# A change to a kernel

A Trainium2 kernel in raw Bass. Each change is traced through the code before it is run; then its result is given, and at the end why.

## The inputs

From the reference program:

~~~python
kernel_name = 'mk_early_fusion_d1_tok_img1024_r4_9fe0ab'
~~~

The reference program's inputs, by name, type and shape:

~~~text
x: float32 [64, 3, 224, 224]
txt: float32 [64, 32, 256]
L0_tok_W_embed: float32 [768, 256]
L0_tok_b_embed: float32 [256]
L0_tok_pos_embed: float32 [1, 196, 256]
L0_attn_Wq: float32 [256, 256]
L0_attn_Wk: float32 [256, 256]
L0_attn_Wv: float32 [256, 256]
L0_attn_Wo: float32 [256, 256]
L0_attn_bo: float32 [256]
L0_ffn_w_up: float32 [1024, 256]
L0_ffn_w_down: float32 [256, 1024]
~~~

## The kernel

This version passes the check below. Parts that the changes do not touch are left out, as marked.

~~~python
from contextlib import ExitStack
import numpy as np
import concourse.bass as bass
from concourse import mybir
ALU = mybir.AluOpType
ACT = mybir.ActivationFunctionType
AX = mybir.AxisListType
F32 = mybir.dt.float32
F32R = mybir.dt.float32r
F16 = mybir.dt.float16
BF16 = mybir.dt.bfloat16
B, C, SIDE, PATCH = 64, 3, 224, 16
# ... lines 13 to 16 left out
R = S // 2
RP1 = NPATCH - R
D, H, HD, FF = 256, 16, 16, 1024
NPAIR = B // 2
# ... lines 21 to 23 left out
PCOLS = PATCH * SIDE
NFF = FF // 128
NXG = [(0, 5), (5, 10), (10, 14)]
HS = H * S
PAD = 16
VW = 1 + 3 * HD
PARTS = [(0, 0), (0, 1), (0, 2), (1, 0), (1, 1), (2, 0)]
KS = len(PARTS) * HD
KM = KS + 3
EPS = 1e-5
# ... lines 34 to 49 stand in the diff
       "ss": 3, "dn": 3}
NDENSE = len(DENSE)
assert NDENSE % 3 == 0
def build(nc, x, txt, w_embed, b_embed, pos, wqkvo, bo, w_upT, w_downT, out):
    qk_scr = nc.dram_tensor("qk_scr", (2, 2, 2, 3, 2, 128, S), BF16, kind="Internal").ap()
    m_scr = nc.dram_tensor("m_scr", (2, 2, 48, S), BF16, kind="Internal").ap()
    with ExitStack() as ctx:
        def sb(name, shape, dt):
            return ctx.enter_context(nc.sbuf_tensor(name, shape, dt))
        def sem(name):
# ... lines 60 to 68 left out
        wup = sb("wup", [128, 2, FF], BF16)
# ... lines 70 to 97 left out
        xn = sb("xn", [R, 4 * D], F32)
# ... lines 99 to 101 left out
        nb2 = sb("nb2", [R, 4], F32)
# ... lines 103 to 105 left out
        sc2 = sb("sc2", [R, 4], F32)
# ... lines 107 to 110 left out
        acc = sb("acc", [128, T2], F32)
        accl = sb("accl", [128, T2], F16)
        ssq = sb("ssq", [R, 4, 4], F32)
        patches = g[0:PROWS].rearrange("p a b -> p (a b)")[:, 0:PCOLS].rearrange(
            "p (h n z) -> p h n z", h=2, n=NS)
        onesf = acc[:, 0:128]
        brow = xn[:, 0:D]
# ... lines 118 to 127 left out
        pe = {n: sem("pe_" + n) for n in ["pix", "emb", "ht", "xt", "qk", "v", "s", "st", "pv", "mt",
                                          "ct", "o", "x2t", "up", "ss", "dn", "init"]}
        a = {n: sem("a_" + n) for n in ["ro", "pix", "emb", "xt", "qk0", "qk1", "v0", "v1", "exp", "mt",
                                        "ct", "x2t", "gelu", "sq", "w", "xn", "xn2"]}
        v = {n: sem("v_" + n) for n in ["pix", "h", "st1", "mv1", "nb", "ve1", "ve2", "rm2", "sc2", "rms", "cx", "xt", "qkr", "vr", "v2",
                                        "max", "m0", "mr", "m1", "m2", "pl", "cu", "ct", "h2", "st2",
                                        "mv2", "nb2", "x2t", "gl", "accl", "ss", "fin", "w"]}
        p = {n: sem("p_" + n) for n in ["mask", "pl", "gl", "qk2", "bo", "rstd1", "pw2", "acc", "ss", "w"]}
        def began(pair):
            return not isinstance(pair, int) or pair >= 0
        def count(per, pair, k):
            return (min(pair, NPAIR - 1) if isinstance(pair, int) else pair) * per + k
        def apart(eng):
            eng.sem_inc(s_apart, 1)
        released = {"pix": v["pix"], "emb": a["emb"], "ht": v["h"], "xt": v["xt"], "qk": v["qkr"],
                    "v": v["vr"], "ct": v["ct"], "o": v["h2"], "x2t": v["x2t"], "up": a["gelu"],
                    "ss": v["ss"], "dn": v["fin"]}
        def live(pair):
            return not isinstance(pair, int) or 0 <= pair < NPAIR
        def emptied(pair, name, k):
            m, back = DENSE.index((name, k)) - 3, 0
            while back < 3:
# ... lines 150 to 152 left out
                if other != "spare":
# ... lines 154 to 175 left out
        def bank_of(name, k):
            return dense[:, DENSE.index((name, k)) % 3]
        def hi_view(ap2d):
            return ap2d.bitcast(BF16)[:, 1::2]
# ... lines 180 to 191 left out
        def _(sp):
# ... lines 193 to 226 left out
            def store_parts(pair, par, k):
                if live(pair):
                    sp.wait_ge(p["qk2"], count(4, pair, k + 1))
                    sp.dma_start(qk_scr[par, k % 2, k // 2].rearrange("c b f s -> f c b s"),
                                 qkp[:, k % 2].rearrange("p c (b s) -> p c b s", b=2)
                                 ).then_inc(s_qks[par][k % 2], 16)
            def store_result(pair, hs, blk):
                if live(pair):
                    sp.wait_ge(v["fin"], count(2, pair, blk + 1))
                    sp.dma_start(out[bass.ds(pair * 2, 2), blk * R:blk * R + R].rearrange("b r d -> r b d"),
                                 h[0:R, hs, 2 * D * blk:2 * D * blk + 2 * D].rearrange(
                                     "p (b d) -> p b d", b=2)).then_inc(s_out, 16)
            def step(t, hs):
                u = hs % 2
# ... lines 241 to 244 left out
                load_stacks(t - 1, 1 - u, 0, 1)
                if live(t):
                    if isinstance(t, int) and t < 4:
                        sp.wait_ge(v["w"], 11)
                        apart(sp)
                    if began(t - 4):
                        sp.wait_ge(s_out, count(32, t - 4, 32))
                    sp.dma_start(h[RP1:R, hs, 2 * D:4 * D].rearrange("p (b d) -> p b d", b=2),
                                 txt[bass.ds(t * 2, 2)].rearrange("b r d -> r b d")).then_inc(s_txt, 16)
# ... lines 254 to 265 stand in the diff
        def _(eng):
            def mm(*args, **kw):
                return nc.tensor.matmul(*args, **kw)
            def three(ps, stat, mov, start, stop):
                mm(ps, stat[0], mov[0], start=start, stop=False)
                mm(ps, stat[0], mov[1], start=False, stop=False)
                return mm(ps, stat[1], mov[0], start=False, stop=stop)
            eng.wait_ge(v["w"], 3)
            mm(dense[:, 0, 0:2], onesf, tern[:, 0:2], start=True, stop=True).then_inc(pe["init"], 1)
            eng.wait_ge(p["w"], 6)
            eng.wait_ge(v["w"], 12)
            def pixels(pair, k):
                eng.wait_ge(*emptied(pair, "pix", k))
                ps = bank_of("pix", k)
# ... lines 280 to 286 left out
            def embed(pair, m, ph):
                if ph == 0:
                    eng.wait_ge(*emptied(pair, "emb", m))
                eng.wait_ge(v["pix"], count(6, pair, 3 * ph + 3))
                o = bank_of("emb", m)[:, 0:TP].rearrange("p (b n) -> p b n", b=2)
                for c in range(C):
                    mov = [q[:, ph].rearrange("p (b c n) -> p b c n", b=2, c=C)[:, :, c] for q in pT]
                    stat = [w[:, 2 * c + ph, m * 128:m * 128 + 128] for w in we]
                    last = three(o, stat, mov, ph == 0 and c == 0, ph == 1 and c == 2)
                if ph == 1:
                    last.then_inc(pe["emb"], 1)
            def hidden_rows(pair, blk):
                eng.wait_ge(*emptied(pair, "ht", blk))
                ps = bank_of("ht", blk)
                if blk == 0:
                    eng.wait_ge(a["emb"], count(2, pair, 2))
                w = R if blk == 0 else RP1
                for b in range(2):
                    for m in range(2):
                        c0 = b * NPATCH + blk * R
                        last = nc.tensor.transpose(ps[0:w, b * D + m * 128:b * D + m * 128 + 128],
                                                   hT[:, m, c0:c0 + w], ident[:])
                last.then_inc(pe["ht"], 1)
            def to_columns(pair, name, m, src):
                eng.wait_ge(*emptied(pair, name, m))
                ps = bank_of(name, m)
# ... lines 313 to 318 left out
            def queries_keys(pair, k):
                eng.wait_ge(*emptied(pair, "qk", k))
                ps = bank_of("qk", k)
                if k == 0:
                    eng.wait_ge(v["xt"], count(2, pair, 2))
                for c in range(2):
                    last = three(ps[:, 0:T2], [w[:, k % 2, c, (k // 2) * 128:(k // 2) * 128 + 128] for w in wa],
                                 [q[:, c] for q in aT], c == 0, c == 1)
                last.then_inc(pe["qk"], 1)
            def token_product(pair, name, blk, wi):
                eng.wait_ge(*emptied(pair, name, blk))
                ps = bank_of(name, blk)
                for b in range(2):
                    for c in range(2):
                        last = three(ps[0:R, b * D:b * D + D],
                                     [q[:, c, col(blk, b):col(blk, b) + R] for q in aT],
                                     [w[:, wi, c] for w in wa], c == 0, c == 1)
                last.then_inc(pe[name], 1)
            def up(pair, m):
                eng.wait_ge(*emptied(pair, "up", m))
                ps = bank_of("up", m)
                if m == 0:
                    eng.wait_ge(v["x2t"], count(2, pair, 2))
                for c in range(2):
                    for i in range(2):
                        last = mm(ps[:, 0:T2], wup[:, c, m * 128:m * 128 + 128], xT2[i][:, c],
                                  start=(c == 0 and i == 0), stop=(c == 1 and i == 1))
                last.then_inc(pe["up"], 1)
            def sum_squares(pair):
                eng.wait_ge(*emptied(pair, "ss", 0))
                ps = bank_of("ss", 0)
                eng.wait_ge(v["accl"], count(1, pair, 1))
                for j in range(4):
                    c0 = col(j // 2, j % 2)
                    mm(ps[0:R, j:j + 1], hi_view(acc[:, c0:c0 + R]), onesb[:, 0:1], start=True, stop=False)
                    last = mm(ps[0:R, j:j + 1], accl[:, c0:c0 + R], onesb[:, 0:1], start=False, stop=True)
                last.then_inc(pe["ss"], 1)
            def down(pair, blk, part):
                if part == 0:
                    eng.wait_ge(*emptied(pair, "dn", blk))
                    if blk == 0:
                        eng.wait_ge(v["gl"], count(5, pair, 5))
                        eng.wait_ge(p["gl"], count(3, pair, 3))
                b = part // 2
                c0 = col(blk, b)
                ps = bank_of("dn", blk)[0:R, b * D:b * D + D]
                for m in range(4 * (part % 2), 4 * (part % 2) + 4):
                    mm(ps, hi_view(g[:, m, c0:c0 + R]), wdn[:, m], start=(m == 0), stop=False)
                    last = mm(ps, gl[:, m, c0:c0 + R], wdn[:, m], start=False, stop=(m == NFF - 1))
                if part == 3:
                    last.then_inc(pe["dn"], 1)
# ... lines 370 to 406 left out
            def weighted_values(pair, par, gi):
# ... lines 408 to 421 left out
                for qb in range(2):
                    for i in range(4):
                        hd = 4 * g4 + i
                        o = pvps[:, (4 * qb + i) * VW:(4 * qb + i) * VW + VW]
                        for kb in range(qb + 1):
                            c0 = i * S + qb * R if kb == 0 else 2 * T2 + i * R
                            val = vp[:, par, 2 * kb + b, hd]
                            mm(o, hi_view(P_[:, c0:c0 + 128]), val, start=(kb == 0), stop=False)
# ... lines 430 to 443 left out
            def step(t, hs):
                u = hs % 2
                A, Bm, Cc, Dd = live(t), live(t - 1), live(t - 2), live(t - 3)
                for n in range(24):
                    if Bm and n == 13:
                        maxima_rows(t - 1, 0)
                    scores_columns(t, n)
                    if Bm:
                        scores_rows(t, n)
                    if Cc and n == 0:
                        maxima_rows(t - 2, 1)
# ... lines 455 to 512 stand in the diff
            act = nc.scalar.activation
            gf = g[:].rearrange("p a b -> p (a b)")
            eng.wait_ge(s_w, 16 * 7)
            act(we[0][:].rearrange("p a b -> p (a b)"), gf[:, 0:1536], ACT.Copy).then_inc(a["w"], 1)
            act(wa[0][:].rearrange("p a b c -> p (a b c)"), gf[:, 1536:3584], ACT.Copy).then_inc(a["w"], 1)
            def reorder(pair, ph):
                if ph == 0:
                    eng.wait_ge(s_pix, count(16, pair, 16))
                    if began(pair - 4):
                        eng.wait_ge(pe["dn"], count(2, pair - 4, 2))
                    if isinstance(pair, int) and pair == 0:
                        eng.wait_ge(v["w"], 11)
                    if began(pair - 1):
                        eng.wait_ge(pe["pix"], count(6, pair - 1, 6))
                half = PCOLS // 2
                act(patches[:, ph].rearrange("p n (q w) -> p q n w", q=8),
                    pix[:, ph * half:ph * half + half].rearrange("p (q n w) -> p q n w", q=8, n=NS),
                    ACT.Copy).then_inc(a["ro"], 1)
            def pixels_hi(pair, k):
                n0, n1 = NXG[k % 3]
                eng.wait_ge(pe["pix"], count(6, pair, k + 1))
                if k == 0:
                    if began(pair - 1):
                        eng.wait_ge(pe["emb"], count(2, pair - 1, 2))
                src = bank_of("pix", k)[:, 0:(n1 - n0) * PROWS].rearrange("p (n r) -> p r n", r=PROWS)
                dst = pT[0][:, k // 3].rearrange("p (r n) -> p r n", n=NS)[:, :, n0:n1]
                act(dst, src, ACT.Copy).then_inc(a["pix"], 1)
            def hi_part(name, m, dst, pair):
                eng.wait_ge(pe[name], count(2, pair, m + 1))
                act(dst[:, m], bank_of(name, m)[:, 0:T2], ACT.Copy).then_inc(a[name], 1)
# ... lines 543 to 555 left out
            def gelu(pair, m):
                eng.wait_ge(pe["up"], count(8, pair, m + 1))
                if m == 0:
                    if began(pair - 1):
                        eng.wait_ge(pe["dn"], count(2, pair - 1, 2))
                    eng.wait_ge(pe["pix"], count(6, pair, 6))
                act(g[:, m], bank_of("up", m)[:, 0:T2], ACT.Gelu).then_inc(a["gelu"], 1)
            def square(pair, m):
                eng.wait_ge(a["gelu"], count(8, pair, m + 1))
                if m >= 2:
                    eng.wait_ge(p["acc"], count(7, pair, max(1, m - 2)))
                else:
                    if began(pair - 1):
                        eng.wait_ge(p["acc"], count(7, pair - 1, 7))
                act(sq[:, m % 2], g[:, m], ACT.Square).then_inc(a["sq"], 1)
            def part_qk(pair, u, k, i):
# ... lines 572 to 575 left out
                eng.wait_ge(pe["qk"], count(4, pair, k + 1))
# ... lines 577 to 580 left out
                act(qkp[:, k % 2, 0], bank_of("qk", k)[:, 0:T2], ACT.Copy).then_inc(a["qk0"], 1)
            def value_part(pair, u, blk, i):
                dst = vp[:, u, 2 * blk:2 * blk + 2].rearrange("p b e c -> p (b e) c")[:, :, 1 + HD * i:1 + HD * i + HD]
                if i == 0:
                    eng.wait_ge(pe["v"], count(2, pair, blk + 1))
                    if blk == 0:
                        if began(pair - 2):
                            eng.wait_ge(pe["pv"], count(8, pair - 2, 8))
                    act(dst, bank_of("v", blk)[0:R, 0:2 * D].rearrange("p (e c) -> p e c", c=HD),
                        ACT.Copy).then_inc(a["v0"], 1)
                else:
                    eng.wait_ge(v["vr"], count(2, pair, blk + 1))
                    act(dst, vr[:].rearrange("p (e c) -> p e c", c=HD), ACT.Copy).then_inc(a["v1"], 1)
            def normalized(src, dst, scale, bias, s_out_, s_bias, pair):
                eng.wait_ge(s_bias, count(1, pair, 1))
                for j in range(4):
                    act(dst[:, j * D:j * D + D], src[:, j * D:j * D + D], ACT.Identity,
                        bias=bias[:, j:j + 1], scale=scale[:, j:j + 1]).then_inc(s_out_, 1)
            def maxima(pair, b):
                eng.wait_ge(pe["mt"], count(2, pair, b + 1))
                if began(pair - 1):
                    eng.wait_ge(s_ms[b], count(16, pair - 1, 16))
                act(mT[:, b], pvps[0:48, 0:256].bitcast(BF16)[:, 0:S], ACT.Copy).then_inc(a["mt"], 1)
            reorder(0, 0)
            reorder(0, 1)
            def step(t, hs):
                u = hs % 2
                A, Bm, Cc, Dd = live(t), live(t - 1), live(t - 2), live(t - 3)
                following = A and (not isinstance(t, int) or t + 1 < NPAIR)
# ... lines 610 to 621 stand in the diff
                    if A and n - 1 in QK_AT:
                        part_qk(t, u, QK_AT[n - 1], 1)
# ... lines 624 to 646 stand in the diff
                            eng.wait_ge(pe["v"], count(2, t - 1, 2))
                        hi_part("xt", 0, aT[0], t)
                        hi_part("xt", 1, aT[0], t)
                    if A and n in QK_AT:
                        part_qk(t, u, QK_AT[n], 0)
                    if Dd:
                        for m in GELU_AT.get(n, ()):
# ... lines 654 to 672 stand in the diff
            tt, ts = nc.vector.tensor_tensor, nc.vector.tensor_scalar
            gf = g[:].rearrange("p a b -> p (a b)")
            hf, h2f = [h[:, i:i + 2].rearrange("p a b -> p (a b)") for i in (0, 2)]
            eng.memset(onesb[:], 1.0)
            for i, e in enumerate((-0.5, 0.5)):
                eng.memset(exps[:, i], e)
            for b in range(2):
                eng.memset(qst[b][:, HS:], 0.0)
                eng.memset(kst[b][:, HS:], 0.0)
# ... lines 682 to 690 left out
            ts(tern[:, 2:4], dense[:, 0, 0:2], 0.5 / (D * FF), None, ALU.mult).then_inc(v["w"], 1)
            ts(tern[:, 4:6], dense[:, 0, 0:2], -0.5 / (D * FF), None, ALU.mult).then_inc(v["w"], 1)
            eng.wait_ge(v["w"], 5)
            for i, (src, dst) in enumerate(((hf, wup[:].rearrange("p a b -> p (a b)")),
                                            (h2f, wdn[:].rearrange("p a b -> p (a b)")))):
                below = gf[:, 0:2048]
                if i == 0:
                    eng.wait_ge(a["w"], 2)
                    tt(we[1][:].rearrange("p a b -> p (a b)"), gf[:, 0:1536],
                       we[0][:].bitcast(F32).rearrange("p a b -> p (a b)"), ALU.subtract).then_inc(v["w"], 1)
                    tt(wa[1][:].rearrange("p a b c -> p (a b c)"), gf[:, 1536:3584],
                       wa[0][:].bitcast(F32).rearrange("p a b c -> p (a b c)"), ALU.subtract).then_inc(v["w"], 1)
# ... lines 703 to 705 left out
                ts(below, src, tern[:, 4 + i:5 + i], None, ALU.is_lt).then_inc(v["w"], 1)
# ... lines 707 to 710 left out
                nc.vector.scalar_tensor_tensor(out=dst, in0=src, scalar=tern[:, 2 + i:3 + i], in1=below,
                                               op0=ALU.is_gt, op1=ALU.subtract).then_inc(v["w"], 1)
            tt(posb[:], posb[:], brow.rearrange("p (o d) -> p o d", o=1).broadcast_to([R, 2, D]),
               ALU.add).then_inc(v["w"], 1)
            eng.wait_ge(v["w"], 12)
            def pixels_lo(pair, k):
                n0, n1 = NXG[k % 3]
                eng.wait_ge(a["pix"], count(6, pair, k + 1))
                src = bank_of("pix", k)[:, 0:(n1 - n0) * PROWS].rearrange("p (n r) -> p r n", r=PROWS)
                hi, lo = [q[:, k // 3].rearrange("p (r n) -> p r n", n=NS)[:, :, n0:n1] for q in
                          (pT[0][:].bitcast(F32), pT[1])]
                tt(lo, src, hi, ALU.subtract).then_inc(v["pix"], 1)
            def lo_part(name, m, hi, lo, pair):
                eng.wait_ge(a[name], count(2, pair, m + 1))
                tt(lo[:, m], bank_of(name, m)[:, 0:T2], hi[:, m], ALU.subtract).then_inc(v[name], 1)
            def remainders(pair, gi):
# ... lines 727 to 733 left out
                tt(pl[gi % 2][:, 0:2 * T2], Pb, hi_view(Pb), ALU.subtract).then_inc(v["pl"], 1)
# ... lines 735 to 745 left out
            def gelu_lo(pair, m):
                eng.wait_ge(a["gelu"], count(8, pair, m + 1))
                if m == 1:
                    if began(pair - 1):
                        eng.wait_ge(pe["dn"], count(2, pair - 1, 2))
                tt(gl[:, m], g[:, m], hi_view(g[:, m]), ALU.subtract).then_inc(v["gl"], 1)
            def residual(pair, hs, blk):
                eng.wait_ge(pe["o"], count(2, pair, blk + 1))
                if blk == 0:
                    eng.wait_ge(p["bo"], count(1, pair, 1))
                w = slice(2 * D * blk, 2 * D * blk + 2 * D)
                tt(h[0:R, hs, w], bank_of("o", blk)[0:R, 0:2 * D], h[0:R, hs, w], ALU.add).then_inc(v["h2"], 1)
# ... lines 758 to 775 left out
            def maxima_parts(pair, b):
# ... lines 777 to 779 left out
                part = [mp[:, b, :, i] for i in range(3)]
                ts(part[0], mx[:, b], -1.0, None, ALU.mult).then_inc(v["m0"], 1)
                eng.wait_ge(v["m0"], count(2, pair, b + 1))
                nc.vector.scalar_tensor_tensor(out=mr[:, b], in0=mx[:, b], scalar=-1.0, in1=part[0],
                                               op0=ALU.mult, op1=ALU.subtract).then_inc(v["mr"], 1)
                eng.wait_ge(v["mr"], count(2, pair, b + 1))
                nc.vector.tensor_copy(part[1], mr[:, b]).then_inc(v["m1"], 1)
                eng.wait_ge(v["m1"], count(2, pair, b + 1))
                tt(part[2], mr[:, b], part[1], ALU.subtract).then_inc(v["m2"], 1)
            def hidden(pair, hs, blk):
                eng.wait_ge(pe["ht"], count(2, pair, blk + 1))
# ... lines 791 to 794 left out
                tt(h[0:w, hs, 2 * D * blk:2 * D * blk + 2 * D].rearrange("p (b d) -> p b d", b=2),
                   bank_of("ht", blk)[0:w].rearrange("p (b d) -> p b d", b=2),
                   posb[0:w, blk].rearrange("p (o d) -> p o d", o=1).broadcast_to([w, 2, D]),
                   ALU.add).then_inc(v["h"], 1)
            def qk_rest(pair, k):
# ... lines 800 to 802 left out
                tt(qkr[:], bank_of("qk", k)[:, 0:T2], qkp[:, k % 2, 0], ALU.subtract).then_inc(v["qkr"], 1)
            def value_rest(pair, u, blk, i):
                dst = [vp[:, u, 2 * blk:2 * blk + 2].rearrange("p b e c -> p (b e) c")[:, :, 1 + HD * k:1 + HD * k + HD]
                       for k in range(3)]
                r3 = vr[:].rearrange("p (e c) -> p e c", c=HD)
                if i == 0:
                    eng.wait_ge(a["v0"], count(2, pair, blk + 1))
                    if blk or began(pair - 1):
                        eng.wait_ge(v["v2"], count(2, pair, blk))
                    tt(r3, bank_of("v", blk)[0:R, 0:2 * D].rearrange("p (e c) -> p e c", c=HD), dst[0],
                       ALU.subtract).then_inc(v["vr"], 1)
                else:
                    eng.wait_ge(a["v1"], count(2, pair, blk + 1))
                    tt(dst[2], r3, dst[1], ALU.subtract).then_inc(v["v2"], 1)
            def bias_of(mv, rstd, nb, s_nb):
                nc.vector.scalar_tensor_tensor(out=nb[:], in0=mv[:, :, 0:1].rearrange("p j o -> p (j o)"),
                                               scalar=-1.0, in1=rstd, op0=ALU.mult,
                                               op1=ALU.mult).then_inc(s_nb, 1)
            def normalize(pair, gi):
                b, g4 = divmod(gi, 4)
                eng.wait_ge(v["cu"], count(8, pair, gi + 1))
                if gi == 0:
                    if began(pair - 1):
                        eng.wait_ge(pe["ct"], count(2, pair - 1, 2))
                dst = cx[:].rearrange("p (q b) d -> p q b d", q=2)[:, :, b, 4 * g4 * HD:4 * g4 * HD + 4 * HD]
                tt(dst.rearrange("p q (e d) -> p q e d", e=4), cu[:, gi % 2].rearrange("p (q e) d -> p q e d", q=2),
                   rs[:, gi % 2].rearrange("p (q e o) -> p q e o", q=2, o=1).broadcast_to([R, 2, 4, HD]),
                   ALU.mult).then_inc(v["cx"], 1)
            def scale_of(pair):
                eng.wait_ge(p["pw2"], count(1, pair, 1))
                tt(rm2[:, 0], pw2[:, 0], pw2[:, 1], ALU.mult).then_inc(v["rm2"], 1)
                eng.wait_ge(v["rm2"], count(3, pair, 1))
                ts(rm2[:, 1], rm2[:, 0], RMS_EPS, None, ALU.add).then_inc(v["rm2"], 1)
# ... lines 836 to 838 left out
                if began(pair - 1):
                    eng.wait_ge(a["xn2"], count(4, pair - 1, 4))
                tt(sc2[:], pw2[:, 0], rm2[:, 2], ALU.mult).then_inc(v["sc2"], 1)
                eng.wait_ge(v["sc2"], count(1, pair, 1))
                bias_of(mv2, sc2[:], nb2, v["nb2"])
            def rms_of(pair):
                eng.wait_ge(p["ss"], count(1, pair, 1))
                ts(ssq[:, 3], ssq[:, 1], RMS_EPS, None, ALU.add).then_inc(v["rms"], 1)
                eng.wait_ge(v["rms"], count(2, pair, 1))
                nc.vector.reciprocal(ssq[:, 2], ssq[:, 3]).then_inc(v["rms"], 1)
                eng.wait_ge(v["rms"], count(2, pair, 2))
            def final(pair, hs, blk):
                eng.wait_ge(pe["dn"], count(2, pair, blk + 1))
                if blk == 0:
                    rms_of(pair)
                for b in range(2):
                    w = slice((2 * blk + b) * D, (2 * blk + b + 1) * D)
                    last = nc.vector.scalar_tensor_tensor(
                        out=h[0:R, hs, w], in0=bank_of("dn", blk)[0:R, b * D:b * D + D],
                        scalar=ssq[:, 2, 2 * blk + b:2 * blk + b + 1], in1=h[0:R, hs, w],
                        op0=ALU.mult, op1=ALU.add)
                last.then_inc(v["fin"], 1)
            def step(t, hs):
# ... lines 862 to 867 stand in the diff
                        maxima_parts(t - 1, n // 12)
# ... lines 869 to 875 stand in the diff
                        moments(h[0:R, (hs + 1) % 4], st2, mv2, v["st2"], v["mv2"], t - 3)
                        eng.wait_ge(v["mv2"], count(4, t - 3, 4))
                        if began(t - 4):
                            eng.wait_ge(p["pw2"], count(1, t - 4, 1))
                        var = mv2[:, :, 1:2].rearrange("p j o -> p (j o)")
                        ts(ve2[:, 0], var, EPS, None, ALU.add)
# ... lines 882 to 894 stand in the diff
                            eng.wait_ge(v["nb"], count(1, t - 1, 1))
                        moments(h[0:R, hs], st1, mv1, v["st1"], v["mv1"], t)
                        eng.wait_ge(v["mv1"], count(4, t, 4))
                        if began(t - 1):
# ... lines 899 to 942 stand in the diff
                        if live(old):
                            collect(old, gi)
                        if live(new):
                            remainders(new, gn)
                        if live(old):
                            normalize(old, gi)
            steps(step, eng)
        @block.gpsimd
        def _(eng):
            tt, ts = nc.gpsimd.tensor_tensor, nc.gpsimd.tensor_scalar
# ... lines 953 to 962 left out
            def causal(pair, gi, k):
# ... lines 964 to 977 left out
                tt(pl[gi % 2][:, w], Pb[:, w], hi_view(Pb[:, w]), ALU.subtract).then_inc(p["pl"], 1)
            def gelu_lo(pair, m):
                eng.wait_ge(a["gelu"], count(8, pair, m + 1))
                if m == 0:
                    if began(pair - 1):
                        eng.wait_ge(pe["dn"], count(2, pair - 1, 2))
                tt(gl[:, m], g[:, m], hi_view(g[:, m]), ALU.subtract).then_inc(p["gl"], 1)
            def qk_last(pair, k):
                eng.wait_ge(a["qk1"], count(4, pair, k + 1))
                tt(qkp[:, k % 2, 2], qkr[:], qkp[:, k % 2, 1], ALU.subtract).then_inc(p["qk2"], 1)
            def accumulate(pair, m):
                eng.wait_ge(a["sq"], count(8, pair, m + 1))
                if m == 1:
                    if began(pair - 1):
                        eng.wait_ge(pe["ss"], count(1, pair - 1, 1))
                    if began(pair - 1):
                        eng.wait_ge(v["accl"], count(1, pair - 1, 1))
                else:
                    eng.wait_ge(p["acc"], count(7, pair, m - 1))
                tt(acc[:], sq[:, 0] if m == 1 else acc[:], sq[:, m % 2], ALU.add).then_inc(p["acc"], 1)
            def step(t, hs):
                A, Bm, Cc, Dd = live(t), live(t - 1), live(t - 2), live(t - 3)
                for n in range(24):
                    if n % 3:
# ... lines 1002 to 1013 stand in the diff
                        tt(rstd1[:], ve1[:], exps[:, 0], ALU.pow).then_inc(p["rstd1"], 1)
# ... lines 1015 to 1026 stand in the diff
                        tt(ssq[:, 1], ssq[:, 0], exps[:, 1], ALU.pow).then_inc(p["ss"], 1)
                    if A and n == 20:
                        eng.wait_ge(a["xn"], count(4, t, 4))
                        hb = h[0:R, hs].rearrange("p (j d) -> p j d", j=4)
                        tt(hb, hb, borow[:].rearrange("p (o d) -> p o d", o=1).broadcast_to([R, 4, D]),
                           ALU.add).then_inc(p["bo"], 1)
            steps(step, eng)
def kernel(x, txt, L0_tok_W_embed, L0_tok_b_embed, L0_tok_pos_embed, L0_attn_Wq, L0_attn_Wk,
           L0_attn_Wv, L0_attn_Wo, L0_attn_bo, L0_ffn_w_up, L0_ffn_w_down):
    import concourse.bacc as bacc
# ... lines 1037 to 1045 left out
    w_upT = np.asarray(L0_ffn_w_up).T.reshape(2, 128, FF).transpose(1, 0, 2).reshape(128, 2 * FF)
# ... lines 1047 to 1063 left out
~~~

## The check

Each version is built for the chip and then run in the instruction-level simulator with its race detector on. The run must end, and the outputs must be finite and agree with the reference within bounds. A version can fail by a data race, a semaphore race, a deadlock, NaN or inf, wrong values, a read of memory that it has not written, or a refusal by the build. The simulator fills memory that was never written with NaN and refuses most reads of bytes that still belong to an earlier tile.

## Change 1, to the kernel above

~~~diff
--- before.py
+++ after.py
@@ -34,16 +34,19 @@
 RMS_EPS = 1e-8
 NEG = -1e30
 DENSE = ([("pix", k) for k in range(6)]
-         + [("emb", 0), ("emb", 1), ("x2t", 0), ("x2t", 1), ("up", 0), ("up", 1), ("up", 2), ("ht", 0),
-            ("ht", 1), ("xt", 0), ("xt", 1), ("up", 3), ("up", 4), ("up", 5), ("up", 6), ("up", 7),
-            ("qk", 0), ("qk", 1), ("v", 0), ("v", 1), ("qk", 2), ("ss", 0), ("dn", 0), ("qk", 3),
-            ("ct", 0), ("ct", 1), ("dn", 1), ("o", 0), ("o", 1), ("spare", 0)])
-QK_AT = {14: 0, 15: 1, 18: 2, 19: 3}
-UP_AT = {7: (0, 1, 2), 12: (3, 4, 5), 13: (6, 7)}
-GELU_AT = {7: (0, 1, 2), 12: (3, 4, 5, 6, 7)}
-SQ_AT = {9: (0,), 10: (1,), 11: (2,), 13: (3, 4), 14: (5,), 15: (6, 7)}
-GLV_AT = {9: (1,), 13: (3,), 14: (5,), 15: (6,), 16: (7,)}
-GLP_AT = {9: (0,), 11: (2,), 14: (4,)}
+         + [("emb", 0), ("x2t", 0), ("x2t", 1), ("up", 0), ("up", 1), ("up", 2), ("emb", 1), ("up", 3),
+            ("up", 4), ("up", 5), ("up", 6), ("up", 7), ("ht", 0), ("ht", 1), ("ss", 0), ("dn", 0),
+            ("xt", 0), ("xt", 1), ("dn", 1), ("qk", 0), ("qk", 1), ("qk", 2), ("qk", 3), ("v", 0),
+            ("v", 1), ("ct", 0), ("ct", 1), ("o", 0), ("o", 1), ("spare", 0)])
+QK_AT = {15: 0, 16: 1, 17: 2, 18: 3}
+DOWN_AT = {13: (0, 1, 2, 3), 14: (4, 5), 15: (6,), 16: (7,)}
+EMB_AT = {3: (0, 0), 4: (0, 1), 6: (1, 0), 7: (1, 1)}
+UP_AT = {5: (0, 1, 2), 8: (3, 4, 5), 9: (6, 7)}
+GELU_AT = {5: (0, 1, 2), 8: (3, 4, 5, 6, 7)}
+SQ_AT = {6: (0, 1), 7: (2,), 8: (3,), 9: (4,), 10: (5,), 11: (6, 7)}
+ACC_AT = {6: (1,), 8: (2,), 9: (3, 4), 10: (5,), 11: (6, 7)}
+GLV_AT = {7: (1,), 9: (3,), 10: (5,), 11: (6, 7)}
+GLP_AT = {7: (0,), 8: (2,), 10: (4,)}
 PER = {"pix": 6, "emb": 2, "ct": 2, "up": 8, "o": 2, "ht": 2, "xt": 2, "qk": 4, "v": 2, "ss": 1,
        "dn": 2, "x2t": 2}
 LAG = {"pix": 0, "emb": 0, "ht": 0, "xt": 0, "qk": 0, "v": 0, "ct": 2, "o": 2, "x2t": 3, "up": 3,
@@ -254,12 +257,13 @@
                 load_stacks(t - 1, 1 - u, 1, 0)
                 maxima(t - 1, 1 - u, 0)
                 load_stacks(t - 1, 1 - u, 1, 1)
-                for k in range(3):
-                    store_parts(t, u, k)
+                store_result(t - 3, (hs + 1) % 4, 0)
+                store_parts(t, u, 0)
+                store_parts(t, u, 1)
+                store_result(t - 3, (hs + 1) % 4, 1)
+                store_parts(t, u, 2)
+                store_parts(t, u, 3)
                 load_stacks(t, u, 0, 0)
-                store_result(t - 3, (hs + 1) % 4, 0)
-                store_parts(t, u, 3)
-                store_result(t - 3, (hs + 1) % 4, 1)
             steps(step, sp)
             sp.wait_ge(s_out, 32 * NPAIR)
         @block.tensor
@@ -455,58 +459,46 @@
                     if A and n < 3:
                         pixels(t, 2 * n)
                         pixels(t, 2 * n + 1)
-                    if A and 3 <= n < 7:
-                        embed(t, (n - 3) // 2, (n - 3) % 2)
-                    if Dd and n == 5:
+                    if A and n in EMB_AT:
+                        embed(t, *EMB_AT[n])
+                    if Dd and n == 4:
                         eng.wait_ge(a["xn2"], count(4, t - 3, 4))
                         to_columns(t - 3, "x2t", 0, xn)
                         to_columns(t - 3, "x2t", 1, xn)
-                    if A and n == 12:
+                    if Dd:
+                        for m in UP_AT.get(n, ()):
+                            up(t - 3, m)
+                    if A and n == 9:
+                        hidden_rows(t, 0)
+                        hidden_rows(t, 1)
+                    if Dd and n == 12:
+                        sum_squares(t - 3)
+                    if A and n == 14:
                         eng.wait_ge(a["xn"], count(4, t, 4))
                         to_columns(t, "xt", 0, xn)
                         to_columns(t, "xt", 1, xn)
-                    if A and n == 14:
-                        queries_keys(t, 0)
-                    if Dd:
-                        for m in UP_AT.get(n, ()):
-                            up(t - 3, m)
-                    if A and n == 8:
-                        hidden_rows(t, 0)
-                        hidden_rows(t, 1)
-                    if A and n == 15:
-                        queries_keys(t, 1)
-                    if A and n in (16, 17):
-                        token_product(t, "v", n - 16, 2)
-                    if A and n == 18:
-                        queries_keys(t, 2)
-                    if Dd and n == 18:
-                        sum_squares(t - 3)
-                        down(t - 3, 0, 0)
-                        down(t - 3, 0, 1)
-                    if A and n == 19:
-                        queries_keys(t, 3)
-                    if Dd and n == 19:
-                        down(t - 3, 0, 2)
-                        down(t - 3, 0, 3)
+                    if Dd and n in (13, 14):
+                        for part in DOWN_AT[n]:
+                            down(t - 3, part // 4, part % 4)
+                    if A and n in QK_AT:
+                        queries_keys(t, QK_AT[n])
+                    if Dd and n in (15, 16):
+                        for part in DOWN_AT[n]:
+                            down(t - 3, part // 4, part % 4)
+                    if A and n in (19, 20):
+                        token_product(t, "v", n - 19, 2)
                     if n % 3 == 1:
                         pair, gi = (t - 2, n // 3 + 2) if n < 18 else (t - 1, n // 3 - 6)
                         if live(pair):
                             weighted_values(pair, u if n < 18 else 1 - u, gi)
-                    if Cc and n == 20:
+                    if Cc and n == 21:
                         eng.wait_ge(v["cx"], count(8, t - 2, 8))
                         to_columns(t - 2, "ct", 0, cx[:].rearrange("p j d -> p (j d)"))
                         to_columns(t - 2, "ct", 1, cx[:].rearrange("p j d -> p (j d)"))
-                    if Dd and n == 20:
-                        down(t - 3, 1, 0)
-                        down(t - 3, 1, 1)
-                    if Cc and n == 21:
+                    if Cc and n == 22:
                         eng.wait_ge(v["ct"], count(2, t - 2, 2))
-                        token_product(t - 2, "o", 0, 3)
-                    if Dd and n == 21:
-                        down(t - 3, 1, 2)
-                        down(t - 3, 1, 3)
-                    if Cc and n == 22:
-                        token_product(t - 2, "o", 1, 3)
+                    if Cc and n in (22, 23):
+                        token_product(t - 2, "o", n - 22, 3)
             steps(step, eng)
         @block.scalar
         def _(eng):
@@ -610,12 +602,17 @@
                 for n in range(24):
                     if Bm and n == 13:
                         maxima(t - 1, 0)
-                    if A and n == 11:
+                    if A and n == 13:
                         if began(t - 1):
                             eng.wait_ge(pe["xt"], count(2, t - 1, 2))
                         if began(t - 3):
                             eng.wait_ge(pe["x2t"], count(2, t - 3, 2))
                         normalized(h[0:R, hs], xn, rstd1[:], nb1, a["xn"], v["nb"], t)
+                    if Dd and n == 3:
+                        eng.wait_ge(pe["xt"], count(2, t - 1, 2))
+                        if began(t - 4):
+                            eng.wait_ge(pe["x2t"], count(2, t - 4, 2))
+                        normalized(h[0:R, (hs + 1) % 4], xn, sc2[:], nb2, a["xn2"], v["nb2"], t - 3)
                     exponential(t, n)
                     if Cc and n == 0:
                         maxima(t - 2, 1)
@@ -624,23 +621,18 @@
                     if A and n < 3:
                         pixels_hi(t, 2 * n)
                         pixels_hi(t, 2 * n + 1)
-                    if Dd and n == 3:
-                        eng.wait_ge(pe["xt"], count(2, t - 1, 2))
-                        if began(t - 4):
-                            eng.wait_ge(pe["x2t"], count(2, t - 4, 2))
-                        normalized(h[0:R, (hs + 1) % 4], xn, sc2[:], nb2, a["xn2"], v["nb2"], t - 3)
-                    if A and n in (5, 7):
-                        m = (n - 5) // 2
+                    if A and n in (5, 8):
+                        m = (n - 5) // 3
                         eng.wait_ge(pe["emb"], count(2, t, m + 1))
                         if m == 0 and began(t - 1):
                             eng.wait_ge(pe["ht"], count(2, t - 1, 2))
                         act(hT[:, m], bank_of("emb", m)[:, 0:TP], ACT.Copy).then_inc(a["emb"], 1)
-                    if Dd and n == 6:
+                    if Dd and n == 4:
                         if began(t - 4):
                             eng.wait_ge(pe["up"], count(8, t - 4, 8))
                         hi_part("x2t", 0, xT2[0], t - 3)
                         hi_part("x2t", 1, xT2[0], t - 3)
-                    if A and n == 12:
+                    if A and n == 14:
                         if began(t - 3):
                             eng.wait_ge(pe["o"], count(2, t - 3, 2))
                         if began(t - 1):
@@ -654,19 +646,19 @@
                             gelu(t - 3, m)
                         for m in SQ_AT.get(n, ()):
                             square(t - 3, m)
-                    if A and n == 17:
+                    if A and n == 20:
                         value_part(t, u, 0, 1)
-                    if A and n in (16, 17):
-                        value_part(t, u, n - 16, 0)
-                    if A and n == 18:
+                    if A and n in (19, 20):
+                        value_part(t, u, n - 19, 0)
+                    if A and n == 21:
                         value_part(t, u, 1, 1)
-                    if Cc and n == 20:
+                    if Cc and n == 21:
                         if A:
                             eng.wait_ge(pe["v"], count(2, t, 2))
                         hi_part("ct", 0, aT[0], t - 2)
                         hi_part("ct", 1, aT[0], t - 2)
-                    if following and n in (22, 23):
-                        reorder(t + 1, n - 22)
+                    if following and n in (19, 22):
+                        reorder(t + 1, (n - 19) // 3)
             steps(step, eng)
         @block.vector
         def _(eng):
@@ -862,6 +854,8 @@
                 u = hs % 2
                 A, Bm, Cc, Dd = live(t), live(t - 1), live(t - 2), live(t - 3)
                 for n in range(24):
+                    if Dd and n == 0:
+                        residual(t - 3, (hs + 1) % 4, 1)
                     if Bm:
                         maxima_unit(t - 1, n)
                     if Bm and n in (11, 23):
@@ -869,7 +863,7 @@
                     if A and n < 3:
                         pixels_lo(t, 2 * n)
                         pixels_lo(t, 2 * n + 1)
-                    if Dd and n == 0:
+                    if Dd and n == 1:
                         eng.wait_ge(v["h2"], count(2, t - 3, 2))
                         if began(t - 4):
                             eng.wait_ge(v["nb2"], count(1, t - 4, 1))
@@ -882,13 +876,13 @@
                         nc.vector.tensor_copy(ve2[:, 1], var).then_inc(v["ve2"], 1)
                     if Dd and n == 2:
                         scale_of(t - 3)
-                    if Dd and n == 6:
+                    if Dd and n == 4:
                         lo_part("x2t", 0, xT2[0], xT2[1], t - 3)
                         lo_part("x2t", 1, xT2[0], xT2[1], t - 3)
-                    if A and n == 8:
+                    if A and n == 9:
                         hidden(t, hs, 0)
                         hidden(t, hs, 1)
-                    if A and n == 9:
+                    if A and n == 10:
                         eng.wait_ge(v["h"], count(2, t, 2))
                         eng.wait_ge(s_txt, count(16, t, 16))
                         if began(t - 1):
@@ -899,44 +893,42 @@
                             eng.wait_ge(p["rstd1"], count(1, t - 1, 1))
                         ts(ve1[:], mv1[:, :, 1:2].rearrange("p j o -> p (j o)"), EPS, None,
                            ALU.add).then_inc(v["ve1"], 1)
-                    if A and n == 10:
+                    if Dd and n == 12:
+                        eng.wait_ge(p["acc"], count(7, t - 3, 7))
+                        if began(t - 4):
+                            eng.wait_ge(pe["ss"], count(1, t - 4, 1))
+                        tt(accl[:], acc[:], hi_view(acc[:]), ALU.subtract).then_inc(v["accl"], 1)
+                    if A and n == 12:
                         eng.wait_ge(p["rstd1"], count(1, t, 1))
                         if began(t - 1):
                             eng.wait_ge(a["xn"], count(4, t - 1, 4))
                         bias_of(mv1, rstd1[:], nb1, v["nb"])
-                    if A and n == 12:
+                    if Dd and n == 13:
+                        eng.wait_ge(pe["ss"], count(1, t - 3, 1))
+                        if began(t - 4):
+                            eng.wait_ge(p["ss"], count(1, t - 4, 1))
+                        ts(ssq[:, 0], bank_of("ss", 0)[0:R, 0:4], 1.0 / FF, None, ALU.mult).then_inc(v["ss"], 1)
+                    if A and n == 14:
                         lo_part("xt", 0, aT[0][:].bitcast(F32), aT[1], t)
                         lo_part("xt", 1, aT[0][:].bitcast(F32), aT[1], t)
+                    if Dd and n in (14, 17):
+                        final(t - 3, (hs + 1) % 4, (n - 14) // 3)
                     if A and n in QK_AT:
                         qk_rest(t, QK_AT[n])
                     if Dd:
                         for m in GLV_AT.get(n, ()):
                             gelu_lo(t - 3, m)
-                    if Dd and n == 17:
-                        eng.wait_ge(p["acc"], count(7, t - 3, 7))
-                        if began(t - 4):
-                            eng.wait_ge(pe["ss"], count(1, t - 4, 1))
-                        tt(accl[:], acc[:], hi_view(acc[:]), ALU.subtract).then_inc(v["accl"], 1)
-                    if Dd and n == 18:
-                        eng.wait_ge(pe["ss"], count(1, t - 3, 1))
-                        if began(t - 4):
-                            eng.wait_ge(p["ss"], count(1, t - 4, 1))
-                        ts(ssq[:, 0], bank_of("ss", 0)[0:R, 0:4], 1.0 / FF, None, ALU.mult).then_inc(v["ss"], 1)
-                    if A and n == 17:
+                    if A and n == 20:
                         value_rest(t, u, 0, 1)
-                    if A and n in (16, 17):
-                        value_rest(t, u, n - 16, 0)
-                    if A and n == 18:
+                    if A and n in (19, 20):
+                        value_rest(t, u, n - 19, 0)
+                    if A and n == 21:
                         value_rest(t, u, 1, 1)
-                    if Dd and n == 19:
-                        final(t - 3, (hs + 1) % 4, 0)
-                    if Cc and n == 20:
+                    if Cc and n == 21:
                         lo_part("ct", 0, aT[0][:].bitcast(F32), aT[1], t - 2)
                         lo_part("ct", 1, aT[0][:].bitcast(F32), aT[1], t - 2)
-                    if Dd and n == 22:
-                        final(t - 3, (hs + 1) % 4, 1)
-                    if Cc and n in (22, 23):
-                        residual(t - 2, (hs + 2) % 4, n - 22)
+                    if Cc and n == 23:
+                        residual(t - 2, (hs + 2) % 4, 0)
                     if n % 3 == 2:
                         old, gi = (t - 2, n // 3 + 2) if n < 18 else (t - 1, n // 3 - 6)
                         new, gn = (t - 2, n // 3 + 3) if n < 15 else (t - 1, n // 3 - 5)
@@ -1002,12 +994,12 @@
                         pair, gi = (t - 2, n // 3 + 3) if n < 15 else (t - 1, n // 3 - 5)
                         if live(pair):
                             causal(pair, gi, n % 3 - 1)
-                    if Dd and n == 0:
+                    if Dd and n == 1:
                         eng.wait_ge(v["ve2"], count(1, t - 3, 1))
                         if began(t - 4):
                             eng.wait_ge(v["sc2"], count(1, t - 4, 1))
                         tt(pw2[:], ve2[:], exps[:], ALU.pow).then_inc(p["pw2"], 1)
-                    if A and n == 9:
+                    if A and n == 10:
                         eng.wait_ge(v["ve1"], count(1, t, 1))
                         if began(t - 1):
                             eng.wait_ge(a["xn"], count(4, t - 1, 4))
@@ -1015,12 +1007,11 @@
                     if A and n - 1 in QK_AT:
                         qk_last(t, QK_AT[n - 1])
                     if Dd:
-                        for m in SQ_AT.get(n, ()):
-                            if m:
-                                accumulate(t - 3, m)
+                        for m in ACC_AT.get(n, ()):
+                            accumulate(t - 3, m)
                         for m in GLP_AT.get(n, ()):
                             gelu_lo(t - 3, m)
-                    if Dd and n == 19:
+                    if Dd and n == 13:
                         eng.wait_ge(v["ss"], count(1, t - 3, 1))
                         if began(t - 4):
                             eng.wait_ge(v["rms"], count(2, t - 4, 2))
~~~

### Trace

1. The hunks in order.
- `DENSE` (which cycles the three `dense` PSUM banks) and the `*_AT` tables are re-laid, and `DOWN_AT`, `EMB_AT` and `ACC_AT` are new.
- SP: `store_result` is interleaved with `store_parts` (`s_out`, `s_qks`).
- PE: embed, up, ht, ss, dn, xt, qk, v, ct and o move to other `n`.
- Scalar: `normalized`, emb, x2t, xt, v, ct and `reorder` move (`xn`, `hT`, `xT2`, `aT`, `vp`, `patches`).
- Vector: `residual(...,1)` moves to the next step at n=0; moments, hidden, accl, ssq, final and v move.
- GpSimd: pw2, rstd1, ss and `accumulate` move.
No allocation or operand shape changes.

2. Does `DENSE` still match PE issue order? There are 6+30=36 entries, so `NDENSE % 3 == 0` holds. Indices: emb0 6, x2t 7-8, up0-2 9-11, emb1 12, up3-7 13-17, ht 18-19, ss 20, dn0 21, xt 22-23, dn1 24, qk0-3 25-28, v 29-30, ct 31-32, o 33-34, spare 35. PE issues emb0 (n=3,4), x2t (4), up0-2 (5), emb1 (6,7), up3-5 (8), up6-7 then ht (9), ss (12), dn0 (13), xt then dn1 (14-16), qk0-3 (15-18), v (19,20), ct (21), o (22,23). The only overlap is dn1 with qk0 and qk1. Those sit in bank 0 against banks 1 and 2, so no `start` clears another open group.

3. Does any bank wait close a cycle in the first half? up0 (bank 0) needs `a["emb"]` 1, at scalar n=5 ahead of the gelus. up1 and up2 need `v["x2t"]`, vector n=4. emb1 needs gelu 1 (scalar n=5). up5 needs `a["emb"]` 2, which scalar n=8 issues before `GELU_AT[8]`. Scalar n=8 then waits for up6 and up7, which PE issues at n=9. They need gelus 4 and 5, earlier in that same scalar run, and come after only the score calls of n=9. The printed order puts `exponential(t, 8)` before these gelus. The bodies of `scores_columns` and `exponential` are left out, so their exact lag is unseen. ht0 and ht1 need gelus 6 and 7: met.

4. Second half. ss needs gelu 8 and `v["accl"]` (vector n=12). dn0 follows ht0 through `v["h"]`. xt0 follows ht1; xt1 follows ss through `v["ss"]` (vector n=13). dn1 needs `v["fin"]` 1: vector n=14 does `lo_part("xt")`, then `final` 0, while PE issues xt before `down` 4. qk2 needs fin 2: vector n=17 runs `final` before `qk_rest(2)`, and PE finishes part 7 at n=16. ct1 needs `vr` 1 (vector n=19), o0 needs `vr` 2 (n=20), o1 needs `v["ct"]`. No cycle here.

5. Vector n=20 calls `normalize(t-1, 0)`, whose `eng.wait_ge(pe["ct"], count(2, pair - 1, 2))` now points at PE n=21. Can PE reach n=21 with vector held there? PE's v1 needs `v["qkr"]` 3; ct0 needs qkr 4 (n=18), ct1 `vr` 1 (n=19), and `v["cx"]` 8 comes from n=17. The row scores of n=21 could need maxima only through unit 20, and `maxima_unit(t-1,20)` heads vector's n=20. Scalar n=20 needs `vr` 1. This path is free. Then scalar n=21 takes `value_part(1,1)` on `vr` 2, issued in vector n=20 before `normalize`.

6. Is the late residual consistent? At step t, (t-2, `(hs+2)%4`, 0) runs at n=23. At step t+1 the same pair is t-3 and its slot is `(hs+1)%4`. It waits `pe["o"]` 2, from PE n=23 of step t, and precedes `moments`, which waits `v["h2"]` 2. Next step's pix0 needs h2 1 and pix1 needs h2 2, both issued before vector reaches `pixels_lo`. The last pair gets Cc at t=NPAIR+1 and Dd at NPAIR+2, which exists because `Dd` work already ran there.

7. Square and accumulate counts: sq m=2..7 wait `p["acc"]` 1,1,2,3,4,5. `ACC_AT` issues 1 at n=6, 2 at 8, 3-4 at 9, 5 at 10, 6-7 at 11. acc3 needs sq3 (scalar 8); acc4 needs sq4 (scalar 9, after acc2); acc5 needs sq5 (scalar 10, after acc3); sq7 needs acc5. Before acc5, GpSimd n=10 does rstd1, needing vector n=10 moments; those need ht from PE n=9 and gelu 7 from scalar n=8, nothing from scalar n=11. Order is sound. `sq[:, m % 2]` is freed by acc m-2 each time.

8. Early `reorder(t+1, 0)` at n=19 writes `patches`, which alias `g`. Readers of `g` for t-3: PE down, both `gelu_lo`, and square. `pe["dn"]` at `count(2, pair - 4, 2)` is exactly t-3, completed at PE n=16. Down waited for `v["gl"]` and `p["gl"]`; ss, issued earlier on PE, followed `accl` and hence all squares. The Trainium skill's TensorE page says matmuls complete in program order, so dn covers them. The pix load's place (lines 241-244) is left out. Gelu writing `g` over pair t's patches is ordered by `pe["up"]`, issued after t's pixels.

9. `xn`: the t-3 use at scalar n=3 waits `pe["xt"]` of t-1; the t use at n=13 waits `pe["x2t"]` of t-3. Bias chains: nb2 comes from vector n=2, after pw2 (GpSimd n=1) and ve2 (vector n=1); nb from vector n=12, after rstd1 (n=10). Neither needs the held scalar step. The `accl` ahead of `bias_of` needs acc7, fed by scalar n=11.

10. `aT`: xt (n=14) waits `pe["o"]` of t-3 and `pe["v"]` of t-1; ct (n=21) waits `pe["v"]` of t. `vp[u]`: value_part waits pv 8 of t-2, PE n=16, before v at n=19. `hT`, `xT2`, `gl`: the first writers by new order (emb m=0; `GLV_AT` m=1; `GLP_AT` m=0) still carry the guards.

11. SP: `store_result` 0 waits fin 1 (vector 14), then parts 0 and 1 (GpSimd 16, 17), fin 2 (vector 17), then parts 2 and 3 (18, 19). Could `final` 1 be held by a store SP has not issued? It needs dn1 and `p["ss"]`, neither from SP. Reuse of `qkp` by k=2 can need store 0 only, issued earlier. The `s_out` wait for t-4 is issued before this step's stores, so only the earlier full 32s can meet it.

12. Weighing: the riskiest new edge is vector n=20 waiting on PE n=21. It closes because, beside `v["cx"]` 8 from n=17, ct0 and ct1 need only `qkr` 4 and `vr` 1. Next is scalar n=8 waiting on PE n=9. No fault is found on the printed lines. What remains is unseen score and exponential lags and the `emptied` edge cases; a cycle would be the likeliest failure. The forecast is a pass.

Verdict before the run: it passes the check (chance of passing: 82 in 100).

### Result

The version passed the check.

## Why change 1 passed

A near version deadlocked:

~~~text
DeadlockException: Deadlock detected!
simulate(): machine quiescent with 49 timeline(s) still parked — deadlock:
  core 0 I-11414: parked on SemWait { wait: SyncWait { sync_type: semaphore, id: 117, ant_name: Some("pe_pix"), wait_mode: sem_ge_imm, wait_value: Some(20), wait_reg: None }, receive_overhead_ns: 8 }
  core 0 I-14360: parked on SemWait { wait: SyncWait { sync_type: semaphore, id: 135, ant_name: Some("a_pix"), wait_mode: sem_ge_imm, wait_value: Some(20), wait_reg: None }, receive_overhead_ns: 7 }
[cut]
~~~

From that version to this one:

~~~diff
--- before.py
+++ after.py
@@ -855,4 +855,6 @@
                 A, Bm, Cc, Dd = live(t), live(t - 1), live(t - 2), live(t - 3)
                 for n in range(24):
+                    if Dd and n == 0:
+                        residual(t - 3, (hs + 1) % 4, 1)
                     if Bm:
                         maxima_unit(t - 1, n)
@@ -862,6 +864,4 @@
                         pixels_lo(t, 2 * n)
                         pixels_lo(t, 2 * n + 1)
-                    if Dd and n == 0:
-                        residual(t - 3, (hs + 1) % 4, 1)
                     if Dd and n == 1:
                         eng.wait_ge(v["h2"], count(2, t - 3, 2))
~~~

The place that could most easily have broken is the second half of the residual, moved to the next step on the vector engine.

In `DENSE`, `("pix", 1)` has index 1. Three entries back, wrapping into the previous step, is index 34, `("o", 1)`. That bank is released by `v["h2"]`, since `released` has `"o": v["h2"]`, and with a lag of 2 the pair is t-3. PE's `pixels(t, 1)` therefore cannot start until `residual(t - 3, (hs + 1) % 4, 1)` has raised `v["h2"]`.

`pixels_lo(t, 1)` waits on `a["pix"]`, which waits on `pe["pix"]`, which needs that same pixels call. The residual must therefore stand ahead of `pixels_lo` in the vector stream. The passing version puts it first at n=0, under `if Dd and n == 0:`.

The near version put it after the `pixels_lo` calls. Its message parks `pe_pix` and `a_pix` at 20 = 6·3 + 2, so pair 3, k=1: step t=3, the first where `Dd` is live. Group 0 got through because its bank needs only `residual(..., 0)`, issued at n=23 of the step before. PE's own parked wait is cut, so `v["h2"]` as its target is likely. The rule comes from the code's bank cycle and each engine's program order; the wrap in `emptied` is partly left out, and the message fits it.

The trace in hindsight. The forecast was right. Step 6 decided it: "pix1 needs h2 2, both issued before vector reaches `pixels_lo`" is exactly the property that the near version lacked. Step 12 ranked the vector n=20 wait as riskiest instead.

Step 7 is false in "freed by acc m-2 each time". For m=2 the wait is `max(1, m - 2)` = 1 and the reader of `sq[:, 0]` is accumulate 1; for m=0 and 1 the wait is on the previous pair's count 7. The ordering still holds.

Steps 3 and 5 leaned on left-out score code, step 11 on left-out reuse of `qkp`, and step 8 left the pixel load open. The pass settles those doubts for the simulator only; the chip was not run.

To carry over. When a bank's release moves into the next step, place it on its engine ahead of any wait fed by that bank's next user; here `residual(..., 1)` must precede `pixels_lo(t, 1)`. Check it at the first step where both are live.
